# A change to a kernel

A Trainium2 kernel in Tile for eight cores. Each change is traced through the code before it is run; then its result is given, and at the end why.

## The inputs

From the reference program:

~~~python
kernel_name = 'mk_flamingo_gated_d1_seqx_r4_1efb4c'
~~~

The reference program's inputs, by name, type and shape, before any split over the cores:

~~~text
x: bfloat16 [8, 256, 512]
ctx_512: bfloat16 [8, 256, 128]
g_xattn: bfloat16 [1]
g_ffn: bfloat16 [1]
L0_xattn_q_norm_w: bfloat16 [512]
L0_xattn_k_norm_w: bfloat16 [128]
L0_xattn_w_out: bfloat16 [512, 512]
L0_ffn_A: bfloat16 [64, 16, 512]
L0_ffn_B: bfloat16 [64, 512, 16]
L0_ffn_W: bfloat16 [512, 512]
L0_ffn_bias: bfloat16 [512]
~~~

## The kernel

This version passes the check below.

~~~python
import contextlib
import math
import numpy as np
import ml_dtypes
import concourse.bass as bass
import concourse.tile as tile
from concourse import mybir
from concourse.libnrt import PhysicalAddress, get_dma_mask_from_physical, logical_to_physical_core_id
BF = mybir.dt.bfloat16
F16 = mybir.dt.float16
F32 = mybir.dt.float32
ALU = mybir.AluOpType
ACTF = mybir.ActivationFunctionType
ENG = mybir.EngineType
T = 256
C = 512
NT = 2
HD = 32
EPS = 1e-5
def input_shard_spec():
    ax = ("core_a", "core_b", "hbm")
    return {"x": (ax, None, None), "ctx_512": (ax, None, None)}
def _consts():
    inv = 1.0 / 10000.0 ** (np.arange(0, HD, 2, dtype=np.float32) / HD)
    fr = np.outer(np.arange(T, dtype=np.float32), inv)
    emb = np.concatenate([fr, fr], -1)
    cos, sin = np.cos(emb), np.sin(emb)
    sgn = np.concatenate([-np.ones(16), np.ones(16)])
    sin = sin * sgn[None]
    cos = cos.reshape(NT, 128, HD).transpose(1, 0, 2).reshape(128, NT * HD)
    sin = sin.reshape(NT, 128, HD).transpose(1, 0, 2).reshape(128, NT * HD)
    p = np.arange(128)
    ident = np.eye(128)
    bd = (p[:, None] // 64 == p[None, :] // 64) / 16.0
    ff = (p[:, None] % 64 == np.arange(64)[None, :]) * 1.0
    cm = (p[None, :] >= p[:, None]) * 1.0
    parts = dict(cm=cm, cos=cos, sin=sin, ident=ident, bd=bd, ff=ff)
    off, o = {}, 0
    for k, v in parts.items():
        off[k] = (o, v.shape[1])
        o += v.shape[1]
    arr = np.concatenate(list(parts.values()), 1).astype(ml_dtypes.bfloat16)
    return arr, off
def kernel(tc, ins, outs):
    nc = tc.nc
    x, ctx = ins["x"], ins["ctx_512"]
    wo_d, A_d, B_d, W_d = (ins[k][:] for k in ("L0_xattn_w_out", "L0_ffn_A", "L0_ffn_B", "L0_ffn_W"))
    out = outs[0][:]
    carr, coff = _consts()
    cdram = nc.inline_tensor(carr)
    with contextlib.ExitStack() as st:
        sb = st.enter_context(tc.sbuf_pool(name="sb", bufs=1))
        wk = st.enter_context(tc.sbuf_pool(name="wk", bufs=2))
        big = st.enter_context(tc.psum_pool(name="big", bufs=2))
        one = st.enter_context(tc.psum_pool(name="one", bufs=4))
        x_sb = sb.tile([128, NT, C], BF, name="x_sb")
        cst = sb.tile([128, carr.shape[1]], BF, name="cst")
        ctx_sb = sb.tile([128, NT, 128], BF, name="ctx_sb")
        qw = sb.tile([128, C], BF, name="qw")
        kw = sb.tile([128, 128], BF, name="kw")
        g2 = sb.tile([128, 2], BF, name="g2")
        bias_b = sb.tile([128, C], BF, name="bias_b")
        w_sb = sb.tile([128, 4, C], BF, name="w_sb")
        wo_sb = sb.tile([128, 4, C], BF, name="wo_sb")
        A_sb = sb.tile([128, 8, C], BF, name="A_sb")
        B_sb = sb.tile([128, 8200], BF, name="B_sb")
        mine = [sb.tile([128, C], BF, name=f"mine{t}") for t in range(NT)]
        recv = [sb.tile([128, 8, n], BF, name=f"recv{i}") for i, n in enumerate((512, 256, 256))]
        outv = out.rearrange("r (t p) c -> p r t c", p=128)
        xv = x[0].rearrange("(t p) c -> p t c", p=128)
        nc.sync.dma_start(out=x_sb[:, 0], in_=xv[:, 0])
        nc.scalar.dma_start(out=cst[:], in_=cdram[:, :])
        nc.sync.dma_start(out=ctx_sb[:], in_=ctx[0].rearrange("(t p) c -> p t c", p=128))
        nc.scalar.dma_start(out=kw[:], in_=ins["L0_xattn_k_norm_w"][:].partition_broadcast(128))
        nc.sync.dma_start(out=qw[:], in_=ins["L0_xattn_q_norm_w"][:].partition_broadcast(128))
        nc.sync.dma_start(out=x_sb[:, 1], in_=xv[:, 1])
        nc.scalar.dma_start(out=g2[:, 0:1], in_=ins["g_xattn"][:].partition_broadcast(128))
        nc.scalar.dma_start(out=g2[:, 1:2], in_=ins["g_ffn"][:].partition_broadcast(128))
        nc.sync.dma_start(out=wo_sb[:], in_=wo_d.rearrange("(a p) e -> p a e", p=128))
        Av = A_d.rearrange("a (rh r8) h -> rh a r8 h", rh=2)
        nc.sync.dma_start(out=A_sb[0:64], in_=Av[0])
        nc.sync.dma_start(out=A_sb[64:128], in_=Av[1])
        nc.sync.dma_start(out=w_sb[:], in_=W_d.rearrange("(a p) e -> p a e", p=128))
        nc.sync.dma_start(out=bias_b[:], in_=ins["L0_ffn_bias"][:].partition_broadcast(128))
        Bv = B_d.rearrange("a j r -> a (j r)")
        nc.sync.dma_start(out=B_sb[0:64, 8:8200], in_=Bv)
        nc.sync.dma_start(out=B_sb[64:128, 0:8192], in_=Bv)
        def cc(name):
            o, n = coff[name]
            return cst[:, o : o + n]
        ident, bd, ff = cc("ident"), cc("bd"), cc("ff")
        cosv = cc("cos").rearrange("p (t d) -> p t d", t=NT)
        sinv = cc("sin").rearrange("p (t d) -> p t d", t=NT)
        nc.scalar.preload_act_table_set("exp_and_others")
        zz = sb.tile([128, 512], BF, name="zz")
        nc.vector.memset(zz[:], 0.0)
        npw = sb.tile([128, 3], F32, name="npw")
        nc.gpsimd.memset(npw[:, 0:2], -0.5)
        nc.gpsimd.memset(npw[:, 2:3], -1.0)
        id16 = sb.tile([128, 128], F16, name="id16")
        krz = sb.tile([128, NT, 4, 128], BF, name="krz")
        vau = sb.tile([128, NT, 4, 34], BF, name="vau")
        nc.gpsimd.memset(krz[:], 0.0)
        nc.gpsimd.memset(vau[:, :, :, 32:34], 1.0)
        ssq = sb.tile([128, NT], F32, name="ssq")
        junk = sb.tile([128, 128], BF, name="junk")
        rk = sb.tile([128, NT], F32, name="rk")
        SC = 1.0 / math.sqrt(HD)
        def warm(n):
            ps = one.tile([128, 512], F32, name="tp")
            for _ in range(n):
                nc.tensor.matmul(ps[:], zz[:, 0:128], zz[:], start=True, stop=True)
        def flat(ap):
            n = len(ap.shape)
            return ap if n == 2 else ap.rearrange("p a b -> p (a b)") if n == 3 else ap.rearrange("p a b c -> p (a b c)")
        def power(dst, src, a, b):
            nc.gpsimd.tensor_scalar(dst, src, a, b, ALU.mult, ALU.add)
            nc.gpsimd.tensor_tensor(dst, dst, npw[:, 0 : dst.shape[1]], ALU.pow)
        def rot(dst, src, sn, nh):
            v = lambda a: a.rearrange("p h (s d) -> p h s d", s=2)
            for s in range(2):
                nc.vector.tensor_tensor(
                    v(dst)[:, :, s, :], v(src)[:, :, 1 - s, :], sn[:, s * 16 : s * 16 + 16].unsqueeze(1).broadcast_to([128, nh, 16]), ALU.mult
                )
        kn = sb.tile([128, NT, 4, 32], BF, name="kn")
        k1 = sb.tile([128, NT, 4, 32], BF, name="k1")
        k2 = sb.tile([128, NT, 4, 32], BF, name="k2")
        kTz = sb.tile([128, NT, 4, 128], BF, name="kTz")
        def k_path():
            nc.vector.tensor_tensor(
                kn[:].rearrange("p t a b -> p t (a b)"), ctx_sb[:], kw[:].unsqueeze(1).broadcast_to([128, NT, 128]), ALU.mult
            )
            nc.vector.tensor_tensor(k1[:], kn[:], cosv.unsqueeze(2).broadcast_to([128, NT, 4, HD]), ALU.mult)
            v = lambda a: a[:].rearrange("p t c (s d) -> p t c s d", s=2)
            for s in range(2):
                nc.vector.tensor_tensor(
                    v(k2)[:, :, :, s, :],
                    v(kn)[:, :, :, 1 - s, :],
                    sinv[:, :, s * 16 : s * 16 + 16].unsqueeze(2).broadcast_to([128, NT, 4, 16]),
                    ALU.mult,
                )
            for t in range(NT):
                kout = krz[:, t].rearrange("p a b -> p (a b)").rearrange("p (x d) -> p x d", d=32)[:, 0:16:5, :]
                nc.vector.tensor_tensor(kout, k1[:, t], k2[:, t], ALU.add)
        def k_T():
            ps = one.tile([128, 1024], BF, name="tp")
            for t in range(NT):
                for c in range(4):
                    nc.tensor.transpose(ps[:, (t * 4 + c) * 128 : (t * 4 + c) * 128 + 128], krz[:, t, c, :], ident)
            for t in range(NT):
                nc.scalar.copy(kTz[:, t].rearrange("p a b -> p (a b)"), ps[:, t * 512 : t * 512 + 512])
        qT = sb.tile([128, NT, 4, 128], BF, name="qT")
        qr_ = {}
        st_ = {}
        def q_stats(t):
            st6 = wk.tile([128, 6], F32, name="st6")
            mv_ = wk.tile([128, 2], F32, name="mv_")
            r = wk.tile([128, 1], F32, name="r")
            nc.vector.bn_stats(st6[:], x_sb[:, t, :])
            nc.vector.bn_aggr(mv_[:], st6[:])
            power(r[:], mv_[:, 1:2], 1.0 + EPS, EPS * EPS)
            st_[t] = dict(mv_=mv_, r=r)
        def q_scales(t):
            d = st_[t]
            rr = wk.tile([128, 1], F32, name="rr")
            er = wk.tile([128, 1], F32, name="er")
            nc.gpsimd.tensor_scalar(rr[:], d["r"][:], 16.0, None, ALU.min)
            nc.gpsimd.tensor_scalar(er[:], rr[:], rr[:], EPS, ALU.mult, ALU.mult)
            d.update(rr=rr, er=er)
        def q_norm(t):
            d = st_[t]
            q = wk.tile([128, 16, HD], BF, name="q")
            f = q[:].rearrange("p h d -> p (h d)")
            if t == 0:
                nc.vector.tensor_scalar(f, x_sb[:, t, :], d["mv_"][:, 0:1], d["r"][:], ALU.subtract, ALU.mult)
            else:
                mr = wk.tile([128, 1], F32, name="mr")
                nc.gpsimd.tensor_scalar(mr[:], d["mv_"][:, 0:1], d["r"][:], -1.0, ALU.mult, ALU.mult)
                nc.scalar.activation(f, x_sb[:, t, :], ACTF.Identity, scale=d["r"][:], bias=mr[:])
            d["q"] = q
        def q_rope(t):
            q = st_[t]["q"]
            qn = wk.tile([128, 16, HD], BF, name="qn")
            q1 = wk.tile([128, 16, HD], BF, name="q1")
            q2 = wk.tile([128, 16, HD], BF, name="q2")
            qr = wk.tile([128, C], BF, name="qr")
            f = lambda a: a[:].rearrange("p h d -> p (h d)")
            nc.vector.tensor_tensor(f(qn), f(q), qw[:], ALU.mult)
            nc.vector.tensor_tensor(q1[:], qn[:], cosv[:, t, :].unsqueeze(1).broadcast_to([128, 16, HD]), ALU.mult)
            rot(q2[:], qn[:], sinv[:, t], 16)
            vin = lambda a: a[:].rearrange("p (c n) d -> p c n d", c=4)
            vout = qr[:].rearrange("p (n c d) -> p c n d", c=4, n=4)
            nc.vector.tensor_tensor(vout, vin(q1), vin(q2), ALU.add)
            qr_[t] = qr
        def q_T(t):
            ps = one.tile([128, 1024], BF, name="tp")
            for n in range(4):
                nc.tensor.transpose(ps[:, n * 128 : n * 128 + 128], qr_[t][:, n * 128 : n * 128 + 128], ident)
            nc.scalar.copy(qT[:, t].rearrange("p n q -> p (n q)"), ps[:, 0:512])
        tg = sb.tile([128, 2], F32, name="tg")
        def tanh_g(i):
            s = tg[:, i : i + 1]
            nc.scalar.activation(s, g2[:, i : i + 1], ACTF.Exp, scale=2.0)
            nc.gpsimd.tensor_scalar(s, s, 1.0, None, ALU.add)
            nc.gpsimd.tensor_tensor(s, s, npw[:, 2:3], ALU.pow)
            nc.gpsimd.tensor_scalar(s, s, -2.0, 1.0, ALU.mult, ALU.add)
        woT = sb.tile([128, 4, C], BF, name="woT")
        AT = sb.tile([128, 4, 8, 128], BF, name="AT")
        WT = sb.tile([128, 4, C], BF, name="WT")
        tgb = sb.tile([128, C], F32, name="tgb")
        def tr_sq(src, k2, evac):
            ps = one.tile([128, 1024], BF, name="tp")
            for k in range(2):
                for jc in range(4):
                    nc.tensor.transpose(
                        ps[:, k * 512 + jc * 128 : k * 512 + jc * 128 + 128], src[:, jc, (k2 * 2 + k) * 128 : (k2 * 2 + k) * 128 + 128], ident
                    )
            evac(ps)
        def wo_T(k2):
            def evac(ps):
                dst = woT[:, k2 * 2 : k2 * 2 + 2, :].rearrange("p a b -> p (a b)")
                if False:
                    nc.scalar.activation(dst, ps[:], ACTF.Copy, scale=tg[:, 0:1])
                else:
                    nc.vector.tensor_scalar(dst, ps[:], tg[:, 0:1], None, ALU.mult)
            tr_sq(wo_sb, k2, evac)
        def W_T(k2):
            tr_sq(w_sb, k2, lambda ps: nc.vector.tensor_copy(WT[:, k2 * 2 : k2 * 2 + 2, :].rearrange("p a b -> p (a b)"), ps[:]))
        def A_T(hc, eng):
            ps = one.tile([128, 1024], BF, name="tp")
            for r8 in range(8):
                nc.tensor.transpose(ps[:, r8 * 128 : r8 * 128 + 128], A_sb[:, r8, hc * 128 : hc * 128 + 128], ident)
            dst = AT[:, hc].rearrange("p a b -> p (a b)")
            if eng == "v":
                nc.vector.tensor_copy(dst, ps[:])
            else:
                nc.scalar.copy(dst, ps[:])
        PT = sb.tile([128, 3, 4, 4, 128], BF, name="PT")
        def S_pair(t, kt, cp):
            u = t + kt
            ps = big.tile([128, 2, 512], F32, name="big")
            for k in range(2):
                c = cp * 2 + k
                nc.tensor.matmul(ps[:, k], kTz[:, kt, c, :], qT[:, t, :, :], start=True, stop=True)
            dst = PT[:, u, cp * 2 : cp * 2 + 2]
            nc.scalar.activation(dst.rearrange("p a n q -> p (a n q)"), flat(ps[:]), ACTF.Exp, scale=rk[:, kt : kt + 1])
            if kt == t:
                nc.vector.tensor_tensor(PT[:, u, cp * 2 + 1], PT[:, u, cp * 2 + 1], cc("cm").unsqueeze(1).broadcast_to([128, 4, 128]), ALU.mult)
                for k in range(1):
                    d = PT[:, u, cp * 2 + k]
                    nc.gpsimd.affine_select(d, d, [[0, 4], [1, 128]], ALU.is_ge, 0.0, base=0, channel_multiplier=-1)
        X_ = {}
        def PV(t):
            pso = [one.tile([128, 8, 64], F32, name="tp") for _ in range(2)]
            for h in range(16):
                c, n = divmod(h, 4)
                for kt in range(t + 1):
                    nc.tensor.matmul(
                        pso[h // 8][:, h % 8, 0:33], PT[:, t + kt, c, n, :], vau[:, kt, c, 0:33], start=kt == 0, stop=kt == t, skip_group_check=True
                    )
            O = wk.tile([128, 16, HD], BF, name="O")
            rs = wk.tile([128, 16, 1], F32, name="rs")
            for b in range(2):
                nc.vector.reciprocal(rs[:, b * 8 : b * 8 + 8], pso[b][:, :, 32:33])
                nc.vector.tensor_tensor(
                    O[:, b * 8 : b * 8 + 8, :], pso[b][:, :, 0:32], rs[:, b * 8 : b * 8 + 8].broadcast_to([128, 8, HD]), ALU.mult
                )
            ps = one.tile([128, 1024], BF, name="tp")
            for i in range(4):
                nc.tensor.transpose(ps[:, i * 128 : i * 128 + 128], O[:, i * 4 : i * 4 + 4, :].rearrange("p h d -> p (h d)"), ident)
            OT = wk.tile([128, 4, 128], BF, name="OT")
            nc.vector.tensor_copy(flat(OT[:]), ps[:, 0:512])
            X_[t] = dict(OT=OT)
        def outproj(t):
            d = X_[t]
            psX = one.tile([128, 512], F32, name="tp")
            for i in range(4):
                nc.tensor.matmul(psX[:], d["OT"][:, i, :], woT[:, i, :], start=i == 0, stop=i == 3)
            x2 = wk.tile([128, C], F32, name="x2")
            s2 = wk.tile([128, 1], F32, name="s2")
            nc.vector.scalar_tensor_tensor(x2[:], psX[:], 1.0, x_sb[:, t, :], ALU.mult, ALU.add, accum_out=s2[:])
            s2r = wk.tile([128, 1], F32, name="s2r")
            rr = st_[t]["rr"]
            nc.vector.tensor_scalar(s2r[:], s2[:], rr[:], 1.0 / 512, ALU.mult, ALU.mult)
            xc = wk.tile([128, C], F16, name="xc")
            nc.vector.tensor_scalar(xc[:], x2[:], rr[:], s2r[:], ALU.mult, ALU.subtract)
            x2b = wk.tile([128, C], F32, name="x2b")
            if t == 0:
                nc.gpsimd.tensor_scalar(tgb[:], bias_b[:], tg[:, 1:2], None, ALU.mult)
            nc.gpsimd.tensor_tensor(x2b[:], x2[:], tgb[:], ALU.add)
            ps = one.tile([128, 1024], F16, name="tp")
            for hc in range(4):
                nc.tensor.transpose(ps[:, hc * 128 : hc * 128 + 128], xc[:, hc * 128 : hc * 128 + 128], id16[:])
            xT = wk.tile([128, 4, 128], F16, name="xT")
            nc.vector.tensor_copy(flat(xT[:]), ps[:, 0:512])
            d.update(x2b=x2b, xT=xT, xc=xc)
        def r2_path(t):
            d = X_[t]
            r2 = wk.tile([128, 1], F32, name="r2")
            junk2 = wk.tile([128, C], BF, name="junk2")
            nc.scalar.activation(junk2[:], d["xc"][:], ACTF.Square, accum_out=r2[:])
            power(r2[:], r2[:], 1.0 / 512, st_[t]["er"][:])
            nc.gpsimd.tensor_tensor(r2[:], r2[:], tg[:, 1:2], ALU.mult)
            d["r2"] = r2
        def vecs(t):
            d = X_[t]
            psV = big.tile([128, 8, 128], F32, name="big")
            sq = wk.tile([128, 8, 128], BF, name="sq")
            vb = wk.tile([128, 8, 128], BF, name="vb")
            for r8 in range(8):
                for hc in range(4):
                    nc.tensor.matmul(psV[:, r8, :], AT[:, hc, r8, :], d["xT"][:, hc, :], start=hc == 0, stop=hc == 3, skip_group_check=True)
                if r8 % 4 == 3:
                    g = slice(r8 - 3, r8 + 1)
                    nc.scalar.activation(flat(sq[:, g]), flat(psV[:, g]), ACTF.Square)
            nc.scalar.copy(flat(vb[:]), flat(psV[:]))
            d.update(sq=sq, vb=vb)
        def route(t):
            d = X_[t]
            psN = one.tile([128, 64], F32, name="tp")
            for r8 in range(8):
                nc.tensor.matmul(psN[:], d["sq"][:, r8, :], ff, start=r8 == 0, stop=r8 == 7)
            top = wk.tile([128, 8], F32, name="top")
            nc.vector.max(top[:], psN[:])
            mask = wk.tile([128, 2, 64], BF, name="mask")
            nc.vector.tensor_scalar(mask[:], psN[:].unsqueeze(1).broadcast_to([128, 2, 64]), top[:, 3:4], None, ALU.is_ge)
            psM = one.tile([128, 128], BF, name="tp")
            nc.tensor.transpose(psM[:], mask[:].rearrange("p a b -> p (a b)"), ident)
            mE = wk.tile([128, 128], BF, name="mE")
            nc.vector.tensor_copy(mE[:], psM[:])
            d["mE"] = mE
            mv = wk.tile([128, 8, 128], BF, name="mv")
            for k in range(2):
                g = slice(k * 4, k * 4 + 4)
                nc.vector.tensor_tensor(mv[:, g], d["vb"][:, g], mE[:].unsqueeze(1).broadcast_to([128, 4, 128]), ALU.mult)
            d["mv"] = mv
        def base(t, halves):
            d = X_[t]
            d["psF"] = {}
            for h0, h1 in halves:
                psF = one.tile([128, 512], F32, name="tp")
                for hc in range(4):
                    nc.tensor.matmul(psF[:, h0:h1], d["xT"][:, hc, :], WT[:, hc, h0:h1], start=hc == 0, stop=False)
                d["psF"][h0] = psF
        Bs = B_sb[:, 8:8200].rearrange("p (j r) -> p j r", r=16)
        def expand(t):
            d = X_[t]
            psE = big.tile([128, 8, 128], F32, name="big")
            ub = wk.tile([128, 4, 128], BF, name="ub")
            u = wk.tile([128, 8, 128], BF, name="u")
            for k in range(2):
                g = slice(k * 4, k * 4 + 4)
                nc.tensor.matmul(psE[:, g, :], bd, d["mv"][:, g, :])
            nc.scalar.copy(flat(ub[:]), flat(psE[:, 4:8]))
            for k in range(2):
                g = slice(k * 4, k * 4 + 4)
                src = ub[:] if k else psE[:, g]
                nc.vector.tensor_tensor(u[:, g], src, d["mE"][:].unsqueeze(1).broadcast_to([128, 4, 128]), ALU.mult)
            d["u"] = u
        def delta(t, h0, h1):
            d = X_[t]
            for r8 in range(8):
                nc.tensor.matmul(d["psF"][h0][:, h0:h1], d["u"][:, r8, :], Bs[:, h0:h1, r8], start=False, stop=r8 == 7)
        def final(t, h0, h1):
            d = X_[t]
            nc.vector.scalar_tensor_tensor(mine[t][:, h0:h1], d["psF"][h0][:, h0:h1], d["r2"][:], d["x2b"][:, h0:h1], ALU.mult, ALU.add)
        def gather(col, sends, recvs):
            for arm in tc.SwitchCoreId([ENG.Pool, ENG.SP], n=128):
                rank = arm.logical % 8
                dst_phys = logical_to_physical_core_id(arm.logical - rank, arm.node_id_4, trn_type="TRN2")
                pa = PhysicalAddress.from_phys(dst_phys, node_id=arm.node_id_4)
                mask_ = get_dma_mask_from_physical(arm.pa.phys, dst_phys)
                if rank != 0:
                    eng = [e for e in range(16) if mask_ >> e & 1]
                    for s, t, h0, h1 in sends:
                        col.remote_dma(
                            recv[s][:, rank],
                            mine[t][:, h0:h1],
                            remote_sem=col.sems[s],
                            pid=pa.pnc,
                            routing_id=pa.rid,
                            dma_engine_mask=sum(1 << e for e in eng[:8]),
                        )
                else:
                    for s, t, h0, h1 in sends:
                        col.wait_entry_barrier(synchronizes=[recv[s][:]])
                        nc.sync.dma_start(out=outv[:, 0, t, h0:h1], in_=mine[t][:, h0:h1])
                    for s, t, h0, h1 in recvs:
                        col.wait_inc(col.sems[s], 7 * 8, acquire=[recv[s][:]])
                        nc.sync.dma_start(out=outv[:, 1:8, t, h0:h1], in_=recv[s][:, 1:8])
        pieces = [(0, 0, 0, 512), (1, 1, 0, 256), (2, 1, 256, 512)]
        with tc.collective(replica_groups=[list(range(8))], shared_outs=[r[:] for r in recv], sems=3) as col:
            warm(8)
            q_stats(0)
            k_path()
            nc.vector.tensor_copy(id16[:], ident)
            for t in range(NT):
                nc.scalar.activation(junk[:], ctx_sb[:, t, :], ACTF.Square, accum_out=ssq[:, t : t + 1])
            power(rk[:], ssq[:], 32.0 / 128, 32 * EPS)
            k_T()
            warm(3)
            q_norm(0)
            q_rope(0)
            q_stats(1)
            q_T(0)
            q_norm(1)
            S_pair(0, 0, 0)
            S_pair(0, 0, 1)
            q_rope(1)
            tanh_g(0)
            tanh_g(1)
            wo_T(0)
            for t in range(NT):
                nc.gpsimd.tensor_copy(vau[:, t, :, 0:32], ctx_sb[:, t, :].rearrange("p (c d) -> p c d", d=HD))
            q_T(1)
            wo_T(1)
            for t in range(NT):
                q_scales(t)
            A_T(0, "v")
            S_pair(1, 0, 0)
            PV(0)
            S_pair(1, 0, 1)
            A_T(1, "v")
            outproj(0)
            S_pair(1, 1, 0)
            A_T(2, "s")
            A_T(3, "v")
            S_pair(1, 1, 1)
            vecs(0)
            PV(1)
            W_T(0)
            r2_path(0)
            route(0)
            outproj(1)
            W_T(1)
            base(0, [(0, 512)])
            expand(0)
            vecs(1)
            delta(0, 0, 512)
            final(0, 0, 512)
            gather(col, pieces[:1], [])
            r2_path(1)
            base(1, [(0, 256), (256, 512)])
            route(1)
            expand(1)
            gather(col, [], pieces[:1])
            delta(1, 0, 256)
            final(1, 0, 256)
            gather(col, pieces[1:2], [])
            delta(1, 256, 512)
            final(1, 256, 512)
            gather(col, pieces[2:], pieces[1:])
~~~

## The check

Each version is built for the chip and then run in the instruction-level simulator with its race detector on. The run must end, and the outputs must be finite and agree with the reference within bounds. A version can fail by a data race, a semaphore race, a deadlock, NaN or inf, wrong values, a read of memory that it has not written, or a refusal by the build. The simulator fills memory that was never written with NaN and refuses most reads of bytes that still belong to an earlier tile. Tile gives a tile its slot at its first write; tiles of one tag take their slots in the order in which the code first writes them, while other ready work may be reordered; a deadlock over slots is found when the kernel is built.

## Change 1, to the kernel above

~~~diff
--- before.py
+++ after.py
@@ -17,6 +17,7 @@
 NT = 2
 HD = 32
 EPS = 1e-5
+LIMIT = 128
 def input_shard_spec():
     ax = ("core_a", "core_b", "hbm")
     return {"x": (ax, None, None), "ctx_512": (ax, None, None)}
@@ -94,9 +95,9 @@
         nc.scalar.preload_act_table_set("exp_and_others")
         zz = sb.tile([128, 512], BF, name="zz")
         nc.vector.memset(zz[:], 0.0)
-        npw = sb.tile([128, 3], F32, name="npw")
+        npw = sb.tile([128, 4], F32, name="npw")
         nc.gpsimd.memset(npw[:, 0:2], -0.5)
-        nc.gpsimd.memset(npw[:, 2:3], -1.0)
+        nc.gpsimd.memset(npw[:, 2:4], -1.0)
         id16 = sb.tile([128, 128], F16, name="id16")
         krz = sb.tile([128, NT, 4, 128], BF, name="krz")
         vau = sb.tile([128, NT, 4, 34], BF, name="vau")
@@ -105,7 +106,6 @@
         ssq = sb.tile([128, NT], F32, name="ssq")
         junk = sb.tile([128, 128], BF, name="junk")
         rk = sb.tile([128, NT], F32, name="rk")
-        SC = 1.0 / math.sqrt(HD)
         def warm(n):
             ps = one.tile([128, 512], F32, name="tp")
             for _ in range(n):
@@ -171,14 +171,9 @@
             d = st_[t]
             q = wk.tile([128, 16, HD], BF, name="q")
             f = q[:].rearrange("p h d -> p (h d)")
-            if t == 0:
-                nc.vector.tensor_scalar(f, x_sb[:, t, :], d["mv_"][:, 0:1], d["r"][:], ALU.subtract, ALU.mult)
-            else:
-                mr = wk.tile([128, 1], F32, name="mr")
-                nc.gpsimd.tensor_scalar(mr[:], d["mv_"][:, 0:1], d["r"][:], -1.0, ALU.mult, ALU.mult)
-                nc.scalar.activation(f, x_sb[:, t, :], ACTF.Identity, scale=d["r"][:], bias=mr[:])
+            nc.vector.tensor_scalar(f, x_sb[:, t, :], d["mv_"][:, 0:1], d["r"][:], ALU.subtract, ALU.mult)
             d["q"] = q
-        def q_rope(t):
+        def q_rope(t, between=()):
             q = st_[t]["q"]
             qn = wk.tile([128, 16, HD], BF, name="qn")
             q1 = wk.tile([128, 16, HD], BF, name="q1")
@@ -186,8 +181,12 @@
             qr = wk.tile([128, C], BF, name="qr")
             f = lambda a: a[:].rearrange("p h d -> p (h d)")
             nc.vector.tensor_tensor(f(qn), f(q), qw[:], ALU.mult)
+            if between:
+                between[0]()
             nc.vector.tensor_tensor(q1[:], qn[:], cosv[:, t, :].unsqueeze(1).broadcast_to([128, 16, HD]), ALU.mult)
             rot(q2[:], qn[:], sinv[:, t], 16)
+            if between:
+                between[1]()
             vin = lambda a: a[:].rearrange("p (c n) d -> p c n d", c=4)
             vout = qr[:].rearrange("p (n c d) -> p c n d", c=4, n=4)
             nc.vector.tensor_tensor(vout, vin(q1), vin(q2), ALU.add)
@@ -198,172 +197,247 @@
                 nc.tensor.transpose(ps[:, n * 128 : n * 128 + 128], qr_[t][:, n * 128 : n * 128 + 128], ident)
             nc.scalar.copy(qT[:, t].rearrange("p n q -> p (n q)"), ps[:, 0:512])
         tg = sb.tile([128, 2], F32, name="tg")
-        def tanh_g(i):
-            s = tg[:, i : i + 1]
-            nc.scalar.activation(s, g2[:, i : i + 1], ACTF.Exp, scale=2.0)
-            nc.gpsimd.tensor_scalar(s, s, 1.0, None, ALU.add)
-            nc.gpsimd.tensor_tensor(s, s, npw[:, 2:3], ALU.pow)
-            nc.gpsimd.tensor_scalar(s, s, -2.0, 1.0, ALU.mult, ALU.add)
+        def tanh_act():
+            nc.scalar.activation(tg[:], g2[:], ACTF.Exp, scale=2.0)
+        def tanh_pool():
+            nc.gpsimd.tensor_scalar(tg[:], tg[:], 1.0, None, ALU.add)
+            nc.gpsimd.tensor_tensor(tg[:], tg[:], npw[:, 2:4], ALU.pow)
+            nc.gpsimd.tensor_scalar(tg[:], tg[:], -2.0, 1.0, ALU.mult, ALU.add)
         woT = sb.tile([128, 4, C], BF, name="woT")
         AT = sb.tile([128, 4, 8, 128], BF, name="AT")
         WT = sb.tile([128, 4, C], BF, name="WT")
         tgb = sb.tile([128, C], F32, name="tgb")
-        def tr_sq(src, k2, evac):
+        tp_ = {}
+        def evac(eng, dst, src):
+            if eng == "v":
+                nc.vector.tensor_copy(dst, src)
+            else:
+                nc.scalar.copy(dst, src)
+        def sq_T(key, src, k2):
             ps = one.tile([128, 1024], BF, name="tp")
             for k in range(2):
                 for jc in range(4):
-                    nc.tensor.transpose(
-                        ps[:, k * 512 + jc * 128 : k * 512 + jc * 128 + 128], src[:, jc, (k2 * 2 + k) * 128 : (k2 * 2 + k) * 128 + 128], ident
-                    )
-            evac(ps)
-        def wo_T(k2):
-            def evac(ps):
-                dst = woT[:, k2 * 2 : k2 * 2 + 2, :].rearrange("p a b -> p (a b)")
-                if False:
-                    nc.scalar.activation(dst, ps[:], ACTF.Copy, scale=tg[:, 0:1])
-                else:
-                    nc.vector.tensor_scalar(dst, ps[:], tg[:, 0:1], None, ALU.mult)
-            tr_sq(wo_sb, k2, evac)
-        def W_T(k2):
-            tr_sq(w_sb, k2, lambda ps: nc.vector.tensor_copy(WT[:, k2 * 2 : k2 * 2 + 2, :].rearrange("p a b -> p (a b)"), ps[:]))
-        def A_T(hc, eng):
+                    o = k * 512 + jc * 128
+                    nc.tensor.transpose(ps[:, o : o + 128], src[:, jc, (k2 * 2 + k) * 128 : (k2 * 2 + k) * 128 + 128], ident)
+            tp_[key, k2] = ps
+        def sq_E(key, dst, k2, eng):
+            evac(eng, dst[:, k2 * 2 : k2 * 2 + 2, :].rearrange("p a b -> p (a b)"), tp_.pop((key, k2))[:])
+        def A_T(hc):
             ps = one.tile([128, 1024], BF, name="tp")
             for r8 in range(8):
                 nc.tensor.transpose(ps[:, r8 * 128 : r8 * 128 + 128], A_sb[:, r8, hc * 128 : hc * 128 + 128], ident)
-            dst = AT[:, hc].rearrange("p a b -> p (a b)")
-            if eng == "v":
-                nc.vector.tensor_copy(dst, ps[:])
-            else:
-                nc.scalar.copy(dst, ps[:])
+            tp_["A", hc] = ps
+        def A_E(hc, eng):
+            evac(eng, AT[:, hc].rearrange("p a b -> p (a b)"), tp_.pop(("A", hc))[:])
         PT = sb.tile([128, 3, 4, 4, 128], BF, name="PT")
-        def S_pair(t, kt, cp):
-            u = t + kt
+        rsall = sb.tile([128, NT, 16, 1], F32, name="rsall")
+        X_ = [dict(), dict()]
+        def tl(t, name, shape, dt):
+            if name not in X_[t]:
+                X_[t][name] = sb.tile(shape, dt, name=f"{name}_{t}")
+            return X_[t][name]
+        def S_mm(t, kt, cp):
             ps = big.tile([128, 2, 512], F32, name="big")
             for k in range(2):
-                c = cp * 2 + k
-                nc.tensor.matmul(ps[:, k], kTz[:, kt, c, :], qT[:, t, :, :], start=True, stop=True)
-            dst = PT[:, u, cp * 2 : cp * 2 + 2]
+                nc.tensor.matmul(ps[:, k], kTz[:, kt, cp * 2 + k, :], qT[:, t, :, :], start=True, stop=True)
+            dst = PT[:, t + kt, cp * 2 : cp * 2 + 2]
             nc.scalar.activation(dst.rearrange("p a n q -> p (a n q)"), flat(ps[:]), ACTF.Exp, scale=rk[:, kt : kt + 1])
-            if kt == t:
-                nc.vector.tensor_tensor(PT[:, u, cp * 2 + 1], PT[:, u, cp * 2 + 1], cc("cm").unsqueeze(1).broadcast_to([128, 4, 128]), ALU.mult)
-                for k in range(1):
-                    d = PT[:, u, cp * 2 + k]
-                    nc.gpsimd.affine_select(d, d, [[0, 4], [1, 128]], ALU.is_ge, 0.0, base=0, channel_multiplier=-1)
-        X_ = {}
-        def PV(t):
-            pso = [one.tile([128, 8, 64], F32, name="tp") for _ in range(2)]
-            for h in range(16):
+        def mask_pool(t, c):
+            d = PT[:, 2 * t, c]
+            nc.gpsimd.affine_select(d, d, [[0, 4], [1, 128]], ALU.is_ge, 0.0, base=0, channel_multiplier=-1)
+        def mask_dve(t, c):
+            d = PT[:, 2 * t, c]
+            nc.vector.tensor_tensor(d, d, cc("cm").unsqueeze(1).broadcast_to([128, 4, 128]), ALU.mult)
+        def pv(t, b):
+            ps = one.tile([128, 8, 64], F32, name="tp")
+            for h in range(b * 8, b * 8 + 8):
                 c, n = divmod(h, 4)
                 for kt in range(t + 1):
-                    nc.tensor.matmul(
-                        pso[h // 8][:, h % 8, 0:33], PT[:, t + kt, c, n, :], vau[:, kt, c, 0:33], start=kt == 0, stop=kt == t, skip_group_check=True
-                    )
-            O = wk.tile([128, 16, HD], BF, name="O")
-            rs = wk.tile([128, 16, 1], F32, name="rs")
-            for b in range(2):
-                nc.vector.reciprocal(rs[:, b * 8 : b * 8 + 8], pso[b][:, :, 32:33])
-                nc.vector.tensor_tensor(
-                    O[:, b * 8 : b * 8 + 8, :], pso[b][:, :, 0:32], rs[:, b * 8 : b * 8 + 8].broadcast_to([128, 8, HD]), ALU.mult
-                )
+                    nc.tensor.matmul(ps[:, h % 8, 0:33], PT[:, t + kt, c, n, :], vau[:, kt, c, 0:33], start=kt == 0, stop=kt == t, skip_group_check=True)
+            tp_["O", t, b] = ps
+        def norm(t, b):
+            ps = tp_.pop(("O", t, b))
+            O = tl(t, "O", [128, 16, HD], BF)
+            g = slice(b * 8, b * 8 + 8)
+            nc.vector.reciprocal(rsall[:, t, g], ps[:, :, 32:33])
+            nc.vector.tensor_tensor(O[:, g, :], ps[:, :, 0:32], rsall[:, t, g].broadcast_to([128, 8, HD]), ALU.mult)
+        def o_T(t):
+            O = X_[t]["O"]
             ps = one.tile([128, 1024], BF, name="tp")
             for i in range(4):
                 nc.tensor.transpose(ps[:, i * 128 : i * 128 + 128], O[:, i * 4 : i * 4 + 4, :].rearrange("p h d -> p (h d)"), ident)
-            OT = wk.tile([128, 4, 128], BF, name="OT")
-            nc.vector.tensor_copy(flat(OT[:]), ps[:, 0:512])
-            X_[t] = dict(OT=OT)
-        def outproj(t):
-            d = X_[t]
-            psX = one.tile([128, 512], F32, name="tp")
+            tp_["OT", t] = ps
+        def o_E(t, eng):
+            evac(eng, flat(tl(t, "OT", [128, 4, 128], BF)[:]), tp_.pop(("OT", t))[:, 0:512])
+        def op_mm(t):
+            ps = one.tile([128, 512], F32, name="tp")
             for i in range(4):
-                nc.tensor.matmul(psX[:], d["OT"][:, i, :], woT[:, i, :], start=i == 0, stop=i == 3)
-            x2 = wk.tile([128, C], F32, name="x2")
-            s2 = wk.tile([128, 1], F32, name="s2")
-            nc.vector.scalar_tensor_tensor(x2[:], psX[:], 1.0, x_sb[:, t, :], ALU.mult, ALU.add, accum_out=s2[:])
-            s2r = wk.tile([128, 1], F32, name="s2r")
-            rr = st_[t]["rr"]
+                nc.tensor.matmul(ps[:], X_[t]["OT"][:, i, :], woT[:, i, :], start=i == 0, stop=i == 3)
+            tp_["X", t] = ps
+        def x2_a(t):
+            x2, s2 = tl(t, "x2", [128, C], F32), tl(t, "s2", [128, 1], F32)
+            nc.vector.scalar_tensor_tensor(x2[:], tp_.pop(("X", t))[:], tg[:, 0:1], x_sb[:, t, :], ALU.mult, ALU.add, accum_out=s2[:])
+        def x2_b(t):
+            x2, s2, rr = X_[t]["x2"], X_[t]["s2"], st_[t]["rr"]
+            s2r, xc = tl(t, "s2r", [128, 1], F32), tl(t, "xc", [128, C], F16)
             nc.vector.tensor_scalar(s2r[:], s2[:], rr[:], 1.0 / 512, ALU.mult, ALU.mult)
-            xc = wk.tile([128, C], F16, name="xc")
             nc.vector.tensor_scalar(xc[:], x2[:], rr[:], s2r[:], ALU.mult, ALU.subtract)
-            x2b = wk.tile([128, C], F32, name="x2b")
-            if t == 0:
-                nc.gpsimd.tensor_scalar(tgb[:], bias_b[:], tg[:, 1:2], None, ALU.mult)
-            nc.gpsimd.tensor_tensor(x2b[:], x2[:], tgb[:], ALU.add)
+        def x2_bias(t):
+            nc.gpsimd.tensor_tensor(tl(t, "x2b", [128, C], F32)[:], X_[t]["x2"][:], tgb[:], ALU.add)
+        def x_T(t):
+            xc = X_[t]["xc"]
             ps = one.tile([128, 1024], F16, name="tp")
             for hc in range(4):
                 nc.tensor.transpose(ps[:, hc * 128 : hc * 128 + 128], xc[:, hc * 128 : hc * 128 + 128], id16[:])
-            xT = wk.tile([128, 4, 128], F16, name="xT")
-            nc.vector.tensor_copy(flat(xT[:]), ps[:, 0:512])
-            d.update(x2b=x2b, xT=xT, xc=xc)
-        def r2_path(t):
-            d = X_[t]
-            r2 = wk.tile([128, 1], F32, name="r2")
-            junk2 = wk.tile([128, C], BF, name="junk2")
-            nc.scalar.activation(junk2[:], d["xc"][:], ACTF.Square, accum_out=r2[:])
+            tp_["xT", t] = ps
+        def x_E(t, eng):
+            evac(eng, flat(tl(t, "xT", [128, 4, 128], F16)[:]), tp_.pop(("xT", t))[:, 0:512])
+        def r2_act(t):
+            nc.scalar.activation(tl(t, "junk2", [128, C], BF)[:], X_[t]["xc"][:], ACTF.Square, accum_out=tl(t, "r2", [128, 1], F32)[:])
+        def r2_pool(t):
+            r2 = X_[t]["r2"]
             power(r2[:], r2[:], 1.0 / 512, st_[t]["er"][:])
             nc.gpsimd.tensor_tensor(r2[:], r2[:], tg[:, 1:2], ALU.mult)
-            d["r2"] = r2
-        def vecs(t):
-            d = X_[t]
-            psV = big.tile([128, 8, 128], F32, name="big")
-            sq = wk.tile([128, 8, 128], BF, name="sq")
-            vb = wk.tile([128, 8, 128], BF, name="vb")
+        def v_mm(t, r0, r1):
+            if r0 == 0:
+                tp_["V", t] = big.tile([128, 8, 128], F32, name="big")
+            for r8 in range(r0, r1):
+                for hc in range(4):
+                    nc.tensor.matmul(tp_["V", t][:, r8, :], AT[:, hc, r8, :], X_[t]["xT"][:, hc, :], start=hc == 0, stop=hc == 3, skip_group_check=True)
+        def v_sq(t, r0, r1):
+            nc.scalar.activation(flat(tl(t, "sq", [128, 8, 128], BF)[:, r0:r1]), flat(tp_["V", t][:, r0:r1]), ACTF.Square)
+        def v_b(t):
+            nc.scalar.copy(flat(tl(t, "vb", [128, 8, 128], BF)[:]), flat(tp_.pop(("V", t))[:]))
+        def n2(t):
+            ps = one.tile([128, 64], F32, name="tp")
             for r8 in range(8):
-                for hc in range(4):
-                    nc.tensor.matmul(psV[:, r8, :], AT[:, hc, r8, :], d["xT"][:, hc, :], start=hc == 0, stop=hc == 3, skip_group_check=True)
-                if r8 % 4 == 3:
-                    g = slice(r8 - 3, r8 + 1)
-                    nc.scalar.activation(flat(sq[:, g]), flat(psV[:, g]), ACTF.Square)
-            nc.scalar.copy(flat(vb[:]), flat(psV[:]))
-            d.update(sq=sq, vb=vb)
-        def route(t):
-            d = X_[t]
-            psN = one.tile([128, 64], F32, name="tp")
-            for r8 in range(8):
-                nc.tensor.matmul(psN[:], d["sq"][:, r8, :], ff, start=r8 == 0, stop=r8 == 7)
-            top = wk.tile([128, 8], F32, name="top")
-            nc.vector.max(top[:], psN[:])
-            mask = wk.tile([128, 2, 64], BF, name="mask")
-            nc.vector.tensor_scalar(mask[:], psN[:].unsqueeze(1).broadcast_to([128, 2, 64]), top[:, 3:4], None, ALU.is_ge)
-            psM = one.tile([128, 128], BF, name="tp")
-            nc.tensor.transpose(psM[:], mask[:].rearrange("p a b -> p (a b)"), ident)
-            mE = wk.tile([128, 128], BF, name="mE")
-            nc.vector.tensor_copy(mE[:], psM[:])
-            d["mE"] = mE
-            mv = wk.tile([128, 8, 128], BF, name="mv")
-            for k in range(2):
-                g = slice(k * 4, k * 4 + 4)
-                nc.vector.tensor_tensor(mv[:, g], d["vb"][:, g], mE[:].unsqueeze(1).broadcast_to([128, 4, 128]), ALU.mult)
-            d["mv"] = mv
-        def base(t, halves):
-            d = X_[t]
-            d["psF"] = {}
-            for h0, h1 in halves:
-                psF = one.tile([128, 512], F32, name="tp")
-                for hc in range(4):
-                    nc.tensor.matmul(psF[:, h0:h1], d["xT"][:, hc, :], WT[:, hc, h0:h1], start=hc == 0, stop=False)
-                d["psF"][h0] = psF
+                nc.tensor.matmul(ps[:], X_[t]["sq"][:, r8, :], ff, start=r8 == 0, stop=r8 == 7)
+            tp_["N", t] = ps
+        def top(t):
+            ps = tp_.pop(("N", t))
+            tp8, mask = tl(t, "top", [128, 8], F32), tl(t, "mask", [128, 2, 64], BF)
+            nc.vector.max(tp8[:], ps[:])
+            nc.vector.tensor_scalar(mask[:], ps[:].unsqueeze(1).broadcast_to([128, 2, 64]), tp8[:, 3:4], None, ALU.is_ge)
+        def m_T(t):
+            ps = one.tile([128, 128], BF, name="tp")
+            nc.tensor.transpose(ps[:], X_[t]["mask"][:].rearrange("p a b -> p (a b)"), ident)
+            tp_["M", t] = ps
+        def m_E(t):
+            nc.vector.tensor_copy(tl(t, "mE", [128, 128], BF)[:], tp_.pop(("M", t))[:])
+        def m4(t):
+            return X_[t]["mE"][:].unsqueeze(1).broadcast_to([128, 4, 128])
+        def mv(t, k):
+            g = slice(k * 4, k * 4 + 4)
+            nc.vector.tensor_tensor(tl(t, "mv", [128, 8, 128], BF)[:, g], X_[t]["vb"][:, g], m4(t), ALU.mult)
+        def vE(t, k):
+            ps = one.tile([128, 4, 128], F32, name="tp")
+            nc.tensor.matmul(ps[:], bd, X_[t]["mv"][:, k * 4 : k * 4 + 4, :])
+            tp_["E", t, k] = ps
+        def ub(t):
+            nc.scalar.copy(flat(tl(t, "ub", [128, 4, 128], BF)[:]), flat(tp_.pop(("E", t, 1))[:]))
+        def u(t, k):
+            src = X_[t]["ub"][:] if k else tp_.pop(("E", t, 0))[:]
+            nc.vector.tensor_tensor(tl(t, "u", [128, 8, 128], BF)[:, k * 4 : k * 4 + 4], src, m4(t), ALU.mult)
+        def base(t, h0, h1):
+            ps = one.tile([128, 512], F32, name="tp")
+            for hc in range(4):
+                nc.tensor.matmul(ps[:, h0:h1], X_[t]["xT"][:, hc, :], WT[:, hc, h0:h1], start=hc == 0, stop=False)
+            tp_["F", t, h0] = ps
         Bs = B_sb[:, 8:8200].rearrange("p (j r) -> p j r", r=16)
-        def expand(t):
-            d = X_[t]
-            psE = big.tile([128, 8, 128], F32, name="big")
-            ub = wk.tile([128, 4, 128], BF, name="ub")
-            u = wk.tile([128, 8, 128], BF, name="u")
-            for k in range(2):
-                g = slice(k * 4, k * 4 + 4)
-                nc.tensor.matmul(psE[:, g, :], bd, d["mv"][:, g, :])
-            nc.scalar.copy(flat(ub[:]), flat(psE[:, 4:8]))
-            for k in range(2):
-                g = slice(k * 4, k * 4 + 4)
-                src = ub[:] if k else psE[:, g]
-                nc.vector.tensor_tensor(u[:, g], src, d["mE"][:].unsqueeze(1).broadcast_to([128, 4, 128]), ALU.mult)
-            d["u"] = u
-        def delta(t, h0, h1):
-            d = X_[t]
-            for r8 in range(8):
-                nc.tensor.matmul(d["psF"][h0][:, h0:h1], d["u"][:, r8, :], Bs[:, h0:h1, r8], start=False, stop=r8 == 7)
+        def delta(t, h0, h1, r0=0, r1=8):
+            for r8 in range(r0, r1):
+                nc.tensor.matmul(tp_["F", t, h0][:, h0:h1], X_[t]["u"][:, r8, :], Bs[:, h0:h1, r8], start=False, stop=r8 == 7)
         def final(t, h0, h1):
             d = X_[t]
-            nc.vector.scalar_tensor_tensor(mine[t][:, h0:h1], d["psF"][h0][:, h0:h1], d["r2"][:], d["x2b"][:, h0:h1], ALU.mult, ALU.add)
+            nc.vector.scalar_tensor_tensor(mine[t][:, h0:h1], tp_.pop(("F", t, h0))[:, h0:h1], d["r2"][:], d["x2b"][:, h0:h1], ALU.mult, ALU.add)
+        okt = sb.tile([128, 2, NT * 16], BF, name="okt")
+        flag = sb.tile([1, 1], mybir.dt.int32, name="flag")
+        fmin = sb.tile([1, 1], F32, name="fmin")
+        def flag_a():
+            r = rsall[:].rearrange("p t h o -> p (t h o)")
+            nc.gpsimd.tensor_scalar(okt[:, 0], r, 1e-20, None, ALU.is_gt)
+            nc.gpsimd.tensor_scalar(okt[:, 1], r, 1e20, None, ALU.is_lt)
+            nc.gpsimd.tensor_tensor(okt[:, 0], okt[:, 0], okt[:, 1], ALU.mult)
+        def flag_mm():
+            ps = one.tile([128, 32], F32, name="tp")
+            nc.tensor.matmul(ps[0:1, :], vau[:, 0, 0, 32:33], okt[:, 0])
+            tp_["flag"] = ps
+        def flag_b():
+            nc.vector.tensor_reduce(fmin[:], tp_.pop("flag")[0:1, :], mybir.AxisListType.X, ALU.min)
+            nc.vector.tensor_copy(flag[:], fmin[:])
+        def safe_attention():
+            mq = sb.tile([128, 128], BF, name="mq")
+            nm = sb.tile([128, NT, 16], BF, name="nm")
+            nm2 = sb.tile([128, 2, 4], F32, name="nm2")
+            nc.gpsimd.memset(mq[:], 0.0)
+            nc.gpsimd.affine_select(mq[:], mq[:], [[-1, 128]], ALU.is_ge, -1e30, base=0, channel_multiplier=1)
+            for t in range(NT):
+                nc.vector.tensor_scalar(krz[:, t].rearrange("p a b -> p (a b)"), krz[:, t].rearrange("p a b -> p (a b)"), rk[:, t : t + 1], None, ALU.mult)
+            k_T()
+            for t in range(NT):
+                for n in range(4):
+                    for kt in range(t + 1):
+                        ps = big.tile([128, 2, 512], F32, name="big")
+                        if kt == t:
+                            nc.tensor.matmul(ps[:, 0], ident, mq[:].unsqueeze(1).broadcast_to([128, 4, 128]), start=True, stop=False)
+                        nc.tensor.matmul(ps[:, 0], qT[:, t, n, :], kTz[:, kt, :, :], start=kt != t, stop=True)
+                        nc.vector.tensor_reduce(nm2[:, kt], ps[:, 0].rearrange("p (c k) -> p c k", c=4), mybir.AxisListType.X, ALU.max, negate=True)
+                    o = nm[:, t].rearrange("p (c n) -> p c n", n=4)[:, :, n]
+                    if t == 0:
+                        nc.vector.tensor_copy(o, nm2[:, 0])
+                    else:
+                        nc.vector.tensor_tensor(o, nm2[:, 0], nm2[:, 1], ALU.min)
+                for kt in range(t + 1):
+                    for c in range(4):
+                        ps = big.tile([128, 2, 512], F32, name="big")
+                        nc.tensor.matmul(ps[:, 0], kTz[:, kt, c, :], qT[:, t, :, :], start=True, stop=False, skip_group_check=True)
+                        for n in range(4):
+                            nc.tensor.matmul(
+                                ps[:, 0, n * 128 : n * 128 + 128],
+                                nm[:, t, c * 4 + n : c * 4 + n + 1].broadcast_to([128, 128]),
+                                ident,
+                                start=False,
+                                stop=True,
+                                skip_group_check=True,
+                            )
+                        nc.scalar.activation(PT[:, t + kt, c].rearrange("p n q -> p (n q)"), ps[:, 0], ACTF.Exp)
+                        if kt == t:
+                            mask_pool(t, c)
+                for b in range(2):
+                    pv(t, b)
+                    norm(t, b)
+        def to_xT(t):
+            o_T(t)
+            o_E(t, "v")
+            op_mm(t)
+            x2_a(t)
+            x2_b(t)
+            x2_bias(t)
+            x_T(t)
+            x_E(t, "v")
+            r2_act(t)
+            r2_pool(t)
+        def to_u(t):
+            v_mm(t, 0, 8)
+            v_sq(t, 0, 8)
+            v_b(t)
+            n2(t)
+            top(t)
+            m_T(t)
+            m_E(t)
+            for k in range(2):
+                mv(t, k)
+                vE(t, k)
+            ub(t)
+            for k in range(2):
+                u(t, k)
+        def guard():
+            rv = nc.values_load(flag[:], engines=[ENG.PE, ENG.Activation, ENG.DVE, ENG.Pool], min_val=0, max_val=128)
+            with tc.If(rv < LIMIT):
+                safe_attention()
+                to_xT(0)
+                to_u(0)
+                to_xT(1)
         def gather(col, sends, recvs):
             for arm in tc.SwitchCoreId([ENG.Pool, ENG.SP], n=128):
                 rank = arm.logical % 8
@@ -389,60 +463,130 @@
                         col.wait_inc(col.sems[s], 7 * 8, acquire=[recv[s][:]])
                         nc.sync.dma_start(out=outv[:, 1:8, t, h0:h1], in_=recv[s][:, 1:8])
         pieces = [(0, 0, 0, 512), (1, 1, 0, 256), (2, 1, 256, 512)]
-        with tc.collective(replica_groups=[list(range(8))], shared_outs=[r[:] for r in recv], sems=3) as col:
+        with tc.collective(replica_groups=[list(range(8))], shared_outs=[r[:] for r in recv], sems=3) as col, tc.manual_schedule():
             warm(8)
             q_stats(0)
             k_path()
-            nc.vector.tensor_copy(id16[:], ident)
             for t in range(NT):
                 nc.scalar.activation(junk[:], ctx_sb[:, t, :], ACTF.Square, accum_out=ssq[:, t : t + 1])
             power(rk[:], ssq[:], 32.0 / 128, 32 * EPS)
             k_T()
+            tanh_act()
+            tanh_pool()
             warm(3)
             q_norm(0)
             q_rope(0)
             q_stats(1)
             q_T(0)
+            sq_T("wo", wo_sb, 0)
+            sq_T("wo", wo_sb, 1)
+            sq_E("wo", woT, 0, "v")
+            S_mm(0, 0, 0)
+            S_mm(0, 0, 1)
             q_norm(1)
-            S_pair(0, 0, 0)
-            S_pair(0, 0, 1)
-            q_rope(1)
-            tanh_g(0)
-            tanh_g(1)
-            wo_T(0)
             for t in range(NT):
                 nc.gpsimd.tensor_copy(vau[:, t, :, 0:32], ctx_sb[:, t, :].rearrange("p (c d) -> p c d", d=HD))
+            mask_pool(0, 0)
+            mask_pool(0, 2)
+            q_rope(1, [lambda: mask_dve(0, 1), lambda: mask_dve(0, 3)])
+            sq_E("wo", woT, 1, "s")
+            pv(0, 0)
+            norm(0, 0)
             q_T(1)
-            wo_T(1)
+            pv(0, 1)
+            norm(0, 1)
+            nc.vector.tensor_copy(id16[:], ident)
             for t in range(NT):
                 q_scales(t)
-            A_T(0, "v")
-            S_pair(1, 0, 0)
-            PV(0)
-            S_pair(1, 0, 1)
-            A_T(1, "v")
-            outproj(0)
-            S_pair(1, 1, 0)
-            A_T(2, "s")
-            A_T(3, "v")
-            S_pair(1, 1, 1)
-            vecs(0)
-            PV(1)
-            W_T(0)
-            r2_path(0)
-            route(0)
-            outproj(1)
-            W_T(1)
-            base(0, [(0, 512)])
-            expand(0)
-            vecs(1)
-            delta(0, 0, 512)
+            S_mm(1, 0, 0)
+            o_T(0)
+            o_E(0, "v")
+            A_T(0)
+            S_mm(1, 0, 1)
+            A_E(0, "v")
+            op_mm(0)
+            A_T(1)
+            x2_a(0)
+            A_E(1, "s")
+            x2_b(0)
+            A_T(2)
+            x_T(0)
+            A_E(2, "v")
+            A_T(3)
+            x_E(0, "v")
+            nc.gpsimd.tensor_scalar(tgb[:], bias_b[:], tg[:, 1:2], None, ALU.mult)
+            x2_bias(0)
+            S_mm(1, 1, 0)
+            A_E(3, "s")
+            v_mm(0, 0, 4)
+            S_mm(1, 1, 1)
+            mask_pool(1, 0)
+            mask_dve(1, 1)
+            v_mm(0, 4, 8)
+            v_sq(0, 0, 4)
+            mask_pool(1, 2)
+            mask_dve(1, 3)
+            v_sq(0, 4, 7)
+            v_sq(0, 7, 8)
+            sq_T("W", w_sb, 0)
+            pv(1, 0)
+            norm(1, 0)
+            n2(0)
+            top(0)
+            pv(1, 1)
+            norm(1, 1)
+            v_b(0)
+            m_T(0)
+            m_E(0)
+            flag_a()
+            o_T(1)
+            o_E(1, "s")
+            mv(0, 0)
+            mv(0, 1)
+            op_mm(1)
+            vE(0, 0)
+            vE(0, 1)
+            flag_mm()
+            sq_T("W", w_sb, 1)
+            ub(0)
+            sq_E("W", WT, 0, "s")
+            r2_act(0)
+            r2_pool(0)
+            x2_a(1)
+            u(0, 0)
+            x2_b(1)
+            flag_b()
+            u(0, 1)
+            x2_bias(1)
+            x_T(1)
+            x_E(1, "v")
+            sq_E("W", WT, 1, "s")
+            r2_act(1)
+            r2_pool(1)
+            guard()
+            v_mm(1, 0, 8)
+            v_sq(1, 0, 4)
+            v_sq(1, 4, 7)
+            v_sq(1, 7, 8)
+            base(0, 0, 512)
+            delta(0, 0, 512, 0, 4)
+            n2(1)
+            v_b(1)
+            delta(0, 0, 512, 4, 8)
+            top(1)
+            m_T(1)
+            m_E(1)
             final(0, 0, 512)
             gather(col, pieces[:1], [])
-            r2_path(1)
-            base(1, [(0, 256), (256, 512)])
-            route(1)
-            expand(1)
+            base(1, 0, 256)
+            mv(1, 0)
+            mv(1, 1)
+            vE(1, 0)
+            vE(1, 1)
+            base(1, 256, 512)
+            ub(1)
+            u(1, 0)
+            u(1, 1)
             gather(col, [], pieces[:1])
             delta(1, 0, 256)
             final(1, 0, 256)
~~~

### Trace

1. Hunks in order.
 - `LIMIT = 128` is added.
 - `npw` widens to four columns, and `SC` goes.
 - `q_norm` uses DVE for both t. `q_rope` gets two callbacks.
 - The tanh becomes one ACT step and one Pool step over `tg[:, 0:2]`.
 - The transposes split into a PE half and an evacuation half, joined by `tp_`.
 - Attention splits into `S_mm`, the masks, `pv` and `norm`. The out-projection scale moves from `woT` into `x2_a`.
 - Per-t tiles move from `wk` to `sb` through `tl`. `psE` leaves tag `big` and becomes two `tp` tiles.
 - A flag and a conditional `guard()` are new.
 - The body is reordered under `tc.manual_schedule()`.

2. Tanh. `power` still reads `npw[:, 0:1]` or `npw[:, 0:2]`, both -0.5. `tanh_pool` uses `npw[:, 2:4]`, shape [128,2] against `tg` [128,2], both set by `memset(npw[:, 2:4], -1.0)`. The result is 1 - 2/(e^{2g}+1), which is tanh. `tanh_act` reads `g2` after its two DMAs. The first reader of `tg` is `x2_a(0)`, much later in the code.

3. Is the gate applied exactly once? `sq_E("wo", ...)` is now a plain copy, and `x2_a` computes `psX * tg[:, 0:1] + x_sb`. That is one scaling, in fp32. Its operands are one PSUM tensor, one SBUF tensor and a pointer scalar; the Trainium skill's PSUM page allows VectorE at most one PSUM tensor input and does not count pointer scalars.

4. Masks. For t=0 the slice is `PT[:, 0, c]`: Pool takes c=0 and 2, DVE takes 1 and 3 inside `q_rope(1, ...)`. All are coded after both `S_mm(0,0,*)` and before `pv(0,0)`. For t=1, `2 * t` = 2 = t+kt with kt=1, the diagonal block. `mask_pool(1,0)` and `mask_dve(1,1)` follow `S_mm(1,1,0)`, the producer of c=0,1 ; c=2,3 follow from `S_mm(1,1,1)`, issued before either. The ones column and values in `vau` are written before `pv(0,0)`. Each diagonal block is masked once.

5. First writers of new or moved names.
 - `id16` is copied before `S_mm(1,0,0)`, and first read by `x_T(0)`.
 - `tgb` is written just before `x2_bias(0)`.
 - `rr` and `er` come from `q_scales`, ahead of `x2_b(0)` and `r2_pool(0)`.
 - `AT` is complete after `A_E(3, "s")`, and `v_mm(0,0,4)` follows it.
 - `sq` columns are covered by 0:4, 4:7 and 7:8.
 - `WT` halves are evacuated before `base(0,...)`.
 - `rsall[:, t]` has both halves from `norm(t,0)` and `norm(t,1)` before `flag_a`.
 
 Every read has an earlier writer under the same name.

6. PSUM space: `big` is 2 × 4 KiB, four banks; `tp` is 4 × 2 KiB, four banks. Eight in all, as the partition has. In `big`, V0 is held from `v_mm(0,0,4)` to `v_b(0)`. Between them only `S_mm(1,1,1)` asks for a slot, and it takes that of `S_mm(1,1,0)` once its Exp has read it. V1 comes after `guard()`. Two slots suffice.

7. Slots of `tp`, by code order.
 - Start: warm, k_T, warm, qT0, each freed by ACT or at once. Then wo0 and wo1, with wo1 held over the rope: one live.
 - `pv(0,0)`, q_T(1), `pv(0,1)`: at most three live.
 - A0 to A3 among X0 and xT0: at most three.
 - From `sq_T("W", w_sb, 0)`: W0 is held. O10, N0, O11, M0 and OT1 come and go. Then X1, E0 and E1 join W0: four live.
 - `flag_mm()` asks for a fifth, and `sq_T("W", w_sb, 1)` for a sixth.

8. Does the fifth form a cycle? PE stands at `flag_mm`. E1 is released by `ub(0)` on ACT, whose inputs are E1 alone; ACT before it holds `v_b(0)` and `o_E(1, "s")`, both on finished PE work. So E1 frees without PE advancing, and the flag can take that slot. Then W1 wants one: `sq_E("W", WT, 0, "s")`, next on ACT, frees W0. X1 and E0 fall to `x2_a(1)` and `u(0,0)` on DVE, which also need nothing from `flag_mm`. The flag itself is freed by `flag_b`, between `x2_b(1)` and `u(0,1)`. No cycle exists between the queues if slots come from a free pool. A builder that placed instructions strictly in one list would stick here; the printed lines do not show how `manual_schedule` treats it.

9. After the guard: F00, N1, M1, then `final(0,...)` frees F00. Next F10, E10, E11 and F1,256 make four, with F00 gone earlier on DVE. `delta(1, ...)` uses keys ("F",1,0) and ("F",1,256), both present, and `final` pops them. At `guard()` itself no `tp` or `big` tile is held, so its inner tiles run from empty pools.

10. Accumulation bits. Within `pv` each head opens and closes its group before the next; a later `first_mm` clears only bits, per the Trainium skill's PSUM page, so finished sums stay. V's eight groups are likewise sequential. F00 stays open across `n2(1)`, but that writes another tile, hence another bank. The split `delta(0,0,512,0,4)` and `(4,8)` has no start between.

11. The flag. lhsT `vau[:, 0, 0, 32:33]` is a column of ones, rhs `okt[:, 0]` is [128,32], out `ps[0:1, :]`. Sums of ones in fp32 give 128. `flag_b` reads only row 0, as written. Converted to int32 it is 128, inside `min_val=0, max_val=128`. Softmax sums for ordinary inputs keep the reciprocal between 1e-20 and 1e20, so `rv < 128` is false and the body is skipped.

12. Could the guard's body fail the build? `pv`, `norm` and `to_u` refill the `tp_` keys they pop, and `tl` returns existing tiles. `ps[:, 0]` is one 512-column bank. Pool touches only SBUF: `mq` and `PT`. The four engines it uses are the four in `values_load`. Its operands are legal by type; `nm` as bf16 is a copy or a min, not a sum.

13. Pool and flag operands: `flag_a` reads and writes SBUF, same partitions throughout, so the GPSIMD warning about other cores' partitions does not apply. SBUF: `tl` keeps two copies as `wk` did, with small additions; no sum is needed. The gather code is unaltered and its pieces are still sent after their `final`.

14. Weighing. Values, masks and scales trace through, and no access lacks an order. The riskiest new access is the first write of the flag tile with W0, X1, E0 and E1 live; it is closed by `ub(0)` on ACT, independent of PE. The remaining doubt is a build deadlock there, or the conditional under the manual schedule. The forecast is a pass.

Verdict before the run: it passes the check (chance of passing: 72 in 100).

### Result

The version passed the check.

## Why change 1 passed

A near version read memory that it had not written, or went out of bounds:

~~~text
concourse.bass_interp.WorkerFailure: Worker process crashed during simulation: 1 (exit code 1), 2 (exit code 1), 3 (exit code 1), 4 (exit code 1), 5 (exit code 1), 6 (exit code 1), 7 (exit code 1), 8 (exit code 1)
Worker 1 raised RuntimeError: Attempt to read data for sbuf tensor vau_146 (id: 26) accessed memory that's partially uninitialized
(The other workers' errors are in this exception's `raised`, and on stderr.)
~~~

From that version to this one:

~~~diff
--- before.py
+++ after.py
@@ -485,4 +485,6 @@
             S_mm(0, 0, 1)
             q_norm(1)
+            for t in range(NT):
+                nc.gpsimd.tensor_copy(vau[:, t, :, 0:32], ctx_sb[:, t, :].rearrange("p (c d) -> p c d", d=HD))
             mask_pool(0, 0)
             mask_pool(0, 2)
~~~

The easiest place to break was `vau`. Its only writers are `nc.gpsimd.memset(vau[:, :, :, 32:34], 1.0)`, which fills columns 32 and 33, and the loop `nc.gpsimd.tensor_copy(vau[:, t, :, 0:32], ctx_sb[:, t, :]...)`, which fills 0 to 31. `pv` reads `vau[:, kt, c, 0:33]` as the moving operand, so 32 of its 33 columns come from the copy. In this change the copy loop stands between `q_norm(1)` and `mask_pool(0, 0)`, before `pv(0, 0)`.

The near version lacks exactly those two lines. Only the ones columns were then written, and the simulator stopped with `sbuf tensor vau_146 (id: 26) accessed memory that's partially uninitialized`. "Partially" fits the memset columns being present; the reading instruction is not named, but `pv(0, 0)` is likely, since its first matmul already reads columns 0 to 32. `flag_mm` reads only column 32, which the memset covers.

The deciding rule comes from the message and the stated check: a plain matmul's read of bytes that nothing wrote, as here of `vau`, is refused. The other tight place, six `tp` requests around `flag_mm()` on four slots, also built and ran: `ub(0)` can free one without PE. On the chip this version is not run.

The trace in hindsight. Step 4 held the deciding check in one clause, "The ones column and values in `vau` are written before `pv(0,0)`", without quoting the two writers; it is true. Step 14 ranked the `tp` slots as riskiest, and the near version shows that `vau` was the riskier access to name.

Step 12 is false in "Pool touches only SBUF: `mq` and `PT`": in the guard's body Pool also runs `x2_bias` and `r2_pool`, so it also reads `x2`, `tgb`, `tg`, `er` and `npw` and writes `x2b` and `r2`. All of these are in SBUF, so the step's conclusion stands. Step 9 is true, and no number of the trace fails a recount.

The pass settles the doubts of steps 8 and 14: no build deadlock arose under `tc.manual_schedule()`, and the conditional built. Step 8 rested on a guess about how slots are given.

To carry over. When a reordering moves or drops a write that fills part of a tile, list every writer of that tile ahead of each reader by column range and compare the union with the range that reader takes.
